# A change to a kernel

A Trainium2 kernel in raw Bass. Each change is traced through the code before it is run; then its result is given, and at the end why.

## The inputs

The reference program's inputs, by name, type and shape:

~~~text
x: float32 [4, 256, 256]
fside_BxSxS_0: float32 [4, 256, 256]
cond_512: float32 [4, 64]
L0_cond_w: float32 [256]
L0_cond_u: float32 [256]
L0_attn_W: float32 [256, 256]
L0_attn_g1: float32 [16]
L0_attn_g2: float32 [16]
L0_attn_g3: float32 [16]
L0_cond2_w: float32 [256]
L0_cond2_u: float32 [256]
L0_ffn_weight: bfloat16 [256, 256]
L0_ffn_bias: bfloat16 [256]
L1_cond_w: float32 [256]
L1_cond_u: float32 [256]
L1_attn_w_q: float32 [256, 256]
L1_attn_w_k: float32 [256, 256]
L1_attn_w_v: float32 [256, 256]
L1_attn_w_o: float32 [256, 256]
L1_cond2_w: float32 [256]
L1_cond2_u: float32 [256]
L1_ffn_w1: float32 [1024, 256]
L1_ffn_w2: float32 [256, 1024]
~~~

## The kernel

This version passes the check below. Parts that the changes do not touch are left out, as marked.

~~~python
from contextlib import ExitStack
import numpy as np
import concourse.bass as bass
from concourse import mybir
ALU = mybir.AluOpType
ACT = mybir.ActivationFunctionType
AX = mybir.AxisListType.X
F32 = mybir.dt.float32
BF16 = mybir.dt.bfloat16
F16 = mybir.dt.float16
UP = 1024.0
FP8 = mybir.dt.float8e4
P = 128
B, T, C = 4, 256, 256
HALF = C // P
TT = T // P
SEG = HALF * T
N = B * SEG
H, D = 16, 16
SLOT = 32
CH = 4
PAIRS = H // 2
LAYERS = 4
HID = 4 * C
EXP30 = float(np.exp(np.float32(30.0)))
ROUND = 12582912.0
EPS_RMS = float(np.finfo(np.float32).eps)
EPS_Q8 = 1e-6
EPS_BIT = 1e-5
BLOCKED = -1e30
QSCALE = float(D) ** -0.5
LOADS = ["ld_k0", "ld_k1", "ld_k2", "ld_k3", "ld_x0", "ld_x1", "ld_x2", "ld_x3", "ld_vec", "ld_cond",
         "ld_ident", "ld_gains", "ld_gcol", "ld_attn0", "ld_ffn0", "ld_attn1", "ld_rope", "ld_w1", "ld_w2"]
STEPS = [
# ... lines 35 to 39 left out
    "gains_done", "ln_bias","qk0_done", "e0_done", "sums_done", "pv0_done", "y0_done", "ytr0_done", "yT0_done",
    "out0_done", "vcols_done", "rows0_done", "turned0_done",
    "amax_done", "w8max_done", "w8bc_done", "w8_done", "xmax_done", "xbc_done", "xq8_done", "ffn0_done", "y8_done",
    "qkproj_done", "vproj_done", "v_ones", "rope_done", "qkp_done", "v1_done", "qtr_done", "qTb_done", "ktr_done",
# ... lines 44 to 49 left out
def build(nc, xT_d, kT_d, vec_d, cond_d, gains_d, gcol_d, attn0_d, ffn0_d, bias0_d, attn1_d, w1_d, w2_d,
          ident_d, rope_d, out_d):
    ctx = ExitStack()
    with ctx:
        def sb(name, shape, dt=F32):
            return ctx.enter_context(nc.sbuf_tensor(name, shape, dt))
        S = {n: ctx.enter_context(nc.semaphore(n)) for n in LOADS + STEPS}
# ... lines 57 to 62 left out
        G = [sb(f"G{l}", [P, N]) for l in range(LAYERS)]
        EU = [sb(f"EU{i}", [P, N]) for i in range(2)]
        DT = [sb(f"DT{i}", [P, N + 8]) for i in range(2)]
        RING = 2
# ... lines 67 to 94 left out
        w8q = sb("w8q", [P, HALF, C], FP8)
        bias8 = sb("bias8", [P, HALF], BF16)
        rope = sb("rope", [P, TT, 2, D])
        kp = sb("kp", [P, 2, 2 * TT * H, SLOT])
        TP = [sb(f"TP{i}", [P, CH, T]) for i in range(4)]
        E = sb("E", [P, 4, 2, 2 * T])
        vt = sb("vt", [P, 3, TT * H, 2 * D])
        rsum = sb("rsum", [P, 2, 4, TT])
        rrec = sb("rrec", [P, 4, 4, TT])
        ytmp = sb("ytmp", [P, TT, 4, D])
        yc = sb("yc", [P, 2, T])
        ytok = sb("ytok", [P, TT, C])
        yT = sb("yT", [P, HALF, T])
        sq = kp[:, 0, TT * H:TT * H + TT * H // 2, :].rearrange("p a b -> p (a b)")
        ss = sb("ss", [P, TT * H])
        rs = sb("rs", [P, TT * H])
        pm = cond[:, 2, 0:B]
        sc8 = cond[:, 2, 8:16]
        wsc = cond[:, 2, 16:24]
        fs = cond[:, 0:2, :].rearrange("p n (a b c) -> p (n a) b c", a=2, b=16)
        def f16(i, half):
            return TP[i][:].rearrange("p c t -> p (c t)").bitcast(F16)[:, half * CH * T:(half + 1) * CH * T] \
                .rearrange("p (c t) -> p c t", c=CH)
        khl, khigh = [f16(i, 0) for i in range(2)], [f16(i, 1) for i in range(2)]
        qhigh, qlow = [f16(2 + i, 0) for i in range(2)], [f16(2 + i, 1) for i in range(2)]
        qT1 = [TP[3], DT[0][:, 0:CH * T].rearrange("p (c t) -> p c t", c=CH)]
        kT1 = [TP[0], TP[1], TP[2]]
        bfv = DT[1][:, 0:2 * CH * T].bitcast(BF16).rearrange("p (n c t) -> p n c t", n=4, c=CH)
        qTb = [bfv[:, 0], bfv[:, 1]]
        kTb = [bfv[:, 2], bfv[:, 3]]
        rot1 = [nf[:, i, :].rearrange("p (h d) -> p h d", d=D) for i in range(2)]
        rot2 = [nb[:, i, :].rearrange("p (h d) -> p h d", d=D) for i in range(2)]
        w1a = G[0][:, :].rearrange("p (h n c) -> p h n c", h=HALF, n=4)
        otile = G[1][:, 0:2 * C].rearrange("p (i c) -> p i c", i=2)
        xq8 = nf[:, 0, :].bitcast(FP8)
        y8 = mv[:, :, :].rearrange("p r c -> p (r c)").bitcast(BF16).rearrange("p (b c) -> p b c", b=B)
        w1f = ek[:, :]
        w2f = ekv[:, :]
        w1q = vf[:, 0:N // 2].bitcast(BF16)
        w2q = vf[:, N // 2:N].bitcast(BF16)
        x3tok = [G[2][:, i * SEG:(i + 1) * SEG].rearrange("p (u c) -> p u c", u=TT) for i in range(B)]
        xrnd = [df[:, i, :].rearrange("p (u c) -> p u c", u=TT) for i in range(2)]
        xqb = [mv[:, i, 0:SEG // 2].bitcast(BF16).rearrange("p (u c) -> p u c", u=TT) for i in range(2)]
        xqT = [db[:, i // 2, (i % 2) * SEG // 2:(i % 2 + 1) * SEG // 2].bitcast(BF16)
               .rearrange("p (u k t) -> p u k t", u=TT, k=HALF) for i in range(B)]
        hrelu = [EU[0][:, i * HID:(i + 1) * HID] for i in range(2)]
        hsq = [EU[1][:, i * HID:(i + 1) * HID] for i in range(2)]
        hqb = [kT[:, i * HID // 2:(i + 1) * HID // 2].bitcast(BF16) for i in range(2)]
        hqT = [kT[:, HID + i * HID // 2:HID + (i + 1) * HID // 2].bitcast(BF16) for i in range(2)]
        PS = ctx.enter_context(nc.psum_tensor("PS", [P, 4, 512], F32))
        PM = ctx.enter_context(nc.psum_tensor("PM", [P, 2, 512], F32))
        PO = ctx.enter_context(nc.psum_tensor("PO", [P, 2, 512], F32))
        def seg(b, lo=0, n=SEG):
            return slice(b * SEG + lo, b * SEG + lo + n)
        def halves(tile):
            return tile[:, 0:N].rearrange("p (b h t) -> p b h t", b=B, h=HALF)
        def wkv_at(n):
            return n // B, n % B, n % RING
        def wkv_slot(p):
            return {0: 0, 3: 1, 6: 2}.get(p % PAIRS, -1)
        def wkv_step(p):
            return B + 3 * (p // PAIRS) + wkv_slot(p)
        def vt_col(buf, row):
            return vt[:, buf, row, :]
        def head_rows(c, g):
            return 4 * c + g
        SLOTS0 = B * PAIRS + 8
        TILES = B * TT
        FFN1_SLOT = [B * PAIRS + 2 + t + (6 if t >= TILES - TT else 0) for t in range(TILES)]
        SLOTS1 = range(-2 * PAIRS, FFN1_SLOT[-1] + 7)
        LEAD = 10
        def max_bank(n):
            return 2 if n >= LEAD or n % 2 == 0 else 0
        def ffn1_tiles(p, lag):
            return [t for t in range(TILES) if FFN1_SLOT[t] + lag == p]
        block = ctx.enter_context(nc.Block())
        @block.sync
        def _(sp):
            for b in range(B):
                sp.dma_start(kT[:, seg(b)], kT_d[:, seg(b)]).then_inc(S[f"ld_k{b}"], 16)
                if b == 0:
                    sp.dma_start(cond[:], cond_d.partition_broadcast(P)).then_inc(S["ld_cond"], 16)
                    sp.dma_start(vec[:], vec_d).then_inc(S["ld_vec"], 16)
            for b in range(B):
                sp.dma_start(xT[:, seg(b)], xT_d[:, seg(b)]).then_inc(S[f"ld_x{b}"], 16)
            sp.dma_start(w0[:], attn0_d).then_inc(S["ld_attn0"], 16)
            sp.dma_start(ident[:], ident_d).then_inc(S["ld_ident"], 16)
            sp.dma_start(gains[:], gains_d.partition_broadcast(P)).then_inc(S["ld_gains"], 16)
            sp.dma_start(gcol[:], gcol_d).then_inc(S["ld_gcol"], 16)
            sp.dma_start(w8[:], ffn0_d).then_inc(S["ld_ffn0"], 16)
            sp.dma_start(bias8[:], bias0_d).then_inc(S["ld_ffn0"], 16)
            sp.dma_start(rope[:], rope_d).then_inc(S["ld_rope"], 16)
            sp.wait_ge(S["a_done"], B)
            sp.dma_start(w1a, attn1_d).then_inc(S["ld_attn1"], 16)
            sp.wait_ge(S["scan_done"], 4 * LAYERS * B)
            sp.wait_ge(S["m_done"], LAYERS * B)
            sp.dma_start(w1f, w1_d).then_inc(S["ld_w1"], 16)
            sp.dma_start(w2f, w2_d).then_inc(S["ld_w2"], 16)
            for t in range(B * TT):
                sp.wait_ge(S["res_done"], t + 1)
                sp.dma_start(out_d[t * P:(t + 1) * P, :], otile[:, t % 2, :]).then_inc(S[f"stored{t % 2}"], 16)
            for i in range(2):
                sp.wait_ge(S[f"stored{i}"], 16 * B * TT // 2)
        @block.gpsimd
        def _(pool):
            count = [0]
            def link(ins):
                count[0] += 1
                ins.then_inc(S["pool_chain"], 1)
                pool.wait_ge(S["pool_chain"], count[0])
            def decay_zero(l):
                pool.wait_ge(S["decay_wide"], l + 1)
                nc.gpsimd.memset(DT[l % 2][:, 0:N + 1:T], 0.0).then_inc(S["decay_tile"], 1)
            def wkv(n):
                l, b, r = wkv_at(n)
                m = EU[l % 2][:, seg(b)]
                pool.wait_ge(S["m_done"], n + 1)
                if n >= RING:
                    pool.wait_ge(S["gate_ready"], n + 1 - RING)
                if n < B:
                    nc.gpsimd.tensor_tensor(mv[:, r], m, vf[:, seg(b)], ALU.mult).then_inc(S["mv_done"], 1)
                else:
                    link(nc.gpsimd.tensor_tensor(mv[:, r], m, vf[:, seg(b)], ALU.mult))
                pool.wait_ge(S["scan_done"], 4 * (n + 1))
                link(nc.gpsimd.tensor_tensor(df[:, r], df[:, r], db[:, r], ALU.add))
                nc.gpsimd.tensor_tensor(df[:, r], df[:, r], m, ALU.add).then_inc(S["den_ready"], 1)
                if n >= B:
                    link(nc.gpsimd.tensor_tensor(nf[:, r], nf[:, r], nb[:, r], ALU.add))
                    nc.gpsimd.tensor_tensor(nf[:, r], nf[:, r], mv[:, r], ALU.add).then_inc(S["num_ready"], 1)
            def v_rows(b):
                pool.wait_ge(S["k0_done"], b + 1)
                if b >= 2:
                    pool.wait_ge(S["pv0_done"], CH * (b - 1))
                nc.gpsimd.tensor_tensor(vt[:, b % 2, :, 0:D], kp[:, b % 2, 0:TT * H, 0:D],
                                        gains[:, 2, None, :].broadcast_to([P, TT * H, D]),
                                        ALU.mult).then_inc(S["v0_done"], 1)
# ... lines 231 to 241 left out
            nc.gpsimd.memset(kp[:, 0], 0.0).then_inc(S["pads_set"], 1)
            wkv(0)
            wkv(1)
            decay_zero(1)
            wkv(2)
            nc.gpsimd.memset(kp[:, 1], 0.0).then_inc(S["pads_set"], 1)
            pool.wait_ge(S["gains_done"], 1)
            v_rows(0)
            wkv(3)
            decay_zero(2)
            nc.gpsimd.memset(ones[:], 1.0).then_inc(S["pads_set"], 1)
            for p in range(B * PAIRS):
                if wkv_slot(p) >= 0:
                    wkv(wkv_step(p))
                if p == 12:
                    decay_zero(3)
# ... lines 258 to 290 left out
        def _(act):
            nc.scalar.preload_act_table_set("exp_and_others")
            def tanh(s, b):
                if s == 0:
                    act.wait_ge(S[f"ld_x{b}"], 16)
                else:
                    act.wait_ge(S["x_done"], B * (s - 1) + b + 1)
                if s == 1:
                    act.wait_ge(S["proj0_done"], b + 1)
                if s == 2:
                    act.wait_ge(S["xq8_done"], b + 1)
                if s == 3:
                    act.wait_ge(S["vproj_done"], b + 1)
                nc.scalar.activation(sg[:, seg(b)], xT[:, seg(b)], ACT.Tanh, scale=0.5).then_inc(S["tanh_done"], 1)
            def eu(l):
                if l >= 2:
                    act.wait_ge(S["den_ready"], B * (l - 1))
                for h in range(HALF):
                    nc.scalar.activation(halves(EU[l % 2])[:, :, h, :], halves(kT)[:, :, h, :], ACT.Exp,
                                         bias=vec[:, 1, l, h:h + 1]).then_inc(S["eu_done"], 1)
            def wkv(n):
                l, b, r = wkv_at(n)
                act.wait_ge(S["den_ready"], n + 1)
                nc.scalar.activation(df[:, r], df[:, r], ACT.Ln, bias=lnmin[:]).then_inc(S["ln_done"], 1)
                act.wait_ge(S["ln_done"], n + 1)
                nc.scalar.activation(df[:, r], df[:, r], ACT.Exp, scale=-1.0).then_inc(S["rec_done"], 1)
            def decay_wide(l):
                act.wait_ge(S["decay_ready"], 1 + LAYERS)
                if l >= 2:
                    act.wait_ge(S["scan_done"], 4 * B * (l - 1))
                nc.scalar.activation(DT[l % 2][:, 0:N].rearrange("p (s t) -> p s t", t=T),
                                     dec[:, l].rearrange("p b h -> p (b h)")[:, :, None]
                                     .broadcast_to([P, B * HALF, T]), ACT.Copy).then_inc(S["decay_wide"], 1)
            for b in range(B):
                act.wait_ge(S[f"ld_k{b}"], 16)
                nc.scalar.activation(ek[:, seg(b)], kT[:, seg(b)], ACT.Exp).then_inc(S["ek_raw"], 1)
                if b == 0:
                    act.wait_ge(S["ld_vec"], 16)
                    nc.scalar.activation(ew[:], vec[:, 0], ACT.Exp).then_inc(S["decay_exp"], 1)
                    act.wait_ge(S["decay_exp"], 1)
                    nc.scalar.activation(dw[:], ew[:], ACT.Exp, scale=-1.0).then_inc(S["decay_exp"], 1)
                    act.wait_ge(S["cond_sum"], 1)
                    nc.scalar.activation(cth[:], csum[:], ACT.Tanh, scale=0.5).then_inc(S["cond_tanh"], 1)
            decay_wide(0)
            eu(0)
            for b in range(B):
                tanh(0, b)
            nc.scalar.preload_act_table_set("natural_log_exp_and_others")
            act.wait_ge(S["ln_bias"], 1)
            wkv(0)
            decay_wide(1)
            eu(1)
            def rms(b):
                act.wait_ge(S["proj0_done"], b + 1)
                if b >= 1:
                    act.wait_ge(S["ss0_done"], b)
                act.wait_ge(S["pads_set"], 2)
                nc.scalar.activation(sq, PM[:, 0, :], ACT.Square).then_inc(S["sq0_done"], 1)
                act.wait_ge(S["ss0_done"], b + 1)
                if b >= 1:
                    act.wait_ge(S["k0_done"], b)
                act.wait_ge(S["pads_set"], 3)
                nc.scalar.activation(rs[:], ss[:], ACT.Ln, scale=1.0 / D, bias=epsc[:]).then_inc(S["rs0_done"], 1)
                act.wait_ge(S["rs0_done"], 2 * b + 1)
                nc.scalar.activation(rs[:], rs[:], ACT.Exp, scale=-0.5).then_inc(S["rs0_done"], 1)
            def kT_copy(b):
                act.wait_ge(S["ktr0_done"], b + 1)
                if b >= 2:
                    act.wait_ge(S["qk0_done"], PAIRS * (b - 1))
                rows = PM[:].rearrange("p k (c t) -> p (k c) t", t=T)
                nc.scalar.activation(khigh[b % 2], rows, ACT.Copy).then_inc(S["kT0_done"], 1)
                nc.scalar.activation(qhigh[b % 2], rows, ACT.Copy, scale=gq[:]).then_inc(S["kT0_done"], 1)
            def yT_copy(b, turned, used, done):
                act.wait_ge(S[turned], b + 1)
                if b >= 1:
                    act.wait_ge(S[used], b)
                nc.scalar.activation(yT[:], PM[:, 1, :].rearrange("p (h t) -> p h t", h=HALF),
                                     ACT.Copy).then_inc(S[done], 1)
            def rows_copy(q, ready, used, done):
                act.wait_ge(S[ready], q + 1)
                if q >= 2:
                    act.wait_ge(S[used], q - 1)
                nc.scalar.activation(yc[:, q % 2], PO[:, q % 2, 0:T], ACT.Copy).then_inc(S[done], 1)
            wkv(1)
            rms(0)
            wkv(2)
            act.wait_ge(S["gains_done"], 1)
            kT_copy(0)
            for p in range(SLOTS0):
                b, j = divmod(p, PAIRS)
                if p < B * PAIRS:
                    act.wait_ge(S["qk0_done"], p + 1)
                    if p >= 4:
                        act.wait_ge(S["pv0_done"], (p - 4) // 2 + 1)
                    nc.scalar.activation(E[:, p % 4], PS[:, 2 * (p % 2):2 * (p % 2) + 2, :], ACT.Exp,
                                         bias=negc[:], scale=escale[:]).then_inc(S["e0_done"], 1)
                if p == 0:
                    wkv(3)
                    decay_wide(2)
                if 1 <= p <= B * PAIRS and wkv_slot(p - 1) >= 0:
                    wkv(wkv_step(p - 1))
                if p % 2 == 0 and 0 <= p // 2 - 2 < B * CH:
                    rows_copy(p // 2 - 2, "pv0_done", "turned0_done", "rows0_done")
                if j == 2 and b + 1 < B:
                    rms(b + 1)
                if j == 5 and b + 1 < B:
                    kT_copy(b + 1)
                if j == 6 and 1 <= b:
                    yT_copy(b - 1, "ytr0_done", "out0_done", "yT0_done")
                if p == 5:
                    eu(2)
                if p == 12:
                    decay_wide(3)
                if p == 14:
                    eu(3)
            for b in range(B):
                tanh(1, b)
            for b in range(B):
                act.wait_ge(S["ffn0_done"], b + 1)
                nc.scalar.activation(y8[:, b], PS[:, b, :], ACT.Copy, scale=sc8[:, 5:6]).then_inc(S["y8_done"], 1)
            def weight_round(n):
                act.wait_ge(S["wscale_done"], 1)
                w = (w1f, w2f)[n]
                nc.scalar.activation(w, w, ACT.Copy, scale=wsc[:, 4 + n:5 + n],
                                     bias=ROUND).then_inc(S["wround_done"], 1)
            def hqT_copy(t):
                act.wait_ge(S["hqtr_done"], t + 1)
                if t >= 2:
                    act.wait_ge(S["ffn1_done"], t - 1)
                nc.scalar.activation(hqT[t % 2], PO[:, 0, :].bitcast(BF16), ACT.Copy,
                                     bias=-128.0).then_inc(S["hqT_done"], 1)
            def square(t):
                act.wait_ge(S["relu_done"], t + 1)
                if t >= 2:
                    act.wait_ge(S["hq_done"], t - 1)
                nc.scalar.activation(hsq[t % 2], hrelu[t % 2], ACT.Square).then_inc(S["sqr_done"], 1)
            def x3_copy(b):
                act.wait_ge(S["tok_done"], b + 1)
                nc.scalar.activation(x3tok[b], PM[:, 1, :].rearrange("p (u c) -> p u c", u=TT),
                                     ACT.Copy).then_inc(S["x3_done"], 1)
            for p in SLOTS1:
                b, j = p // PAIRS, p % PAIRS
                for t in ffn1_tiles(p, 4):
                    hqT_copy(t)
                if j == 0 and b + 2 < B:
                    tanh(2, b + 2)
                if j == 0 and 2 <= b <= B + 1:
                    tanh(3, b - 2)
                if j == 3 and 2 <= b <= B + 1:
                    x3_copy(b - 2)
                for t in ffn1_tiles(p, 1):
                    square(t)
                if 0 <= p < B * PAIRS:
                    if p >= 4:
                        act.wait_ge(S["pv1_done"], (p - 4) // 2 + 1)
                    for i in range(2):
                        act.wait_ge(S["s1_done"], 2 * p + i + 1)
                        nc.scalar.activation(E[:, p % 4, i, 0:384], PS[:, i, 0:384], ACT.Exp,
                                             scale=QSCALE).then_inc(S["e1_done"], 1)
                if p % 2 == 0 and 0 <= p // 2 - 2 < B * CH:
                    rows_copy(p // 2 - 2, "pv1_done", "turned1_done", "rows1_done")
                if j == 1 and b + 2 < B:
                    bb = b + 2
                    if bb == 0:
                        act.wait_ge(S["pv0_done"], B * CH)
                    act.wait_ge(S["vproj_done"], bb + 1)
                    if bb >= 3:
                        act.wait_ge(S["pv1_done"], CH * (bb - 2))
                    nc.scalar.activation(vt[:, bb % 3, :, 0:D], PM[:, 0, :].rearrange("p (h d) -> p h d", d=D),
                                         ACT.Copy).then_inc(S["v1_done"], 1)
                if j == 6 and 1 <= b <= B:
                    yT_copy(b - 1, "ytr1_done", "out1_done", "yT1_done")
                if j == 2 and b + 2 < B:
                    bb = b + 2
# ... lines 465 to 486 left out
        def _(dve):
            count = [0]
            def link(ins):
                count[0] += 1
                ins.then_inc(S["dve_chain"], 1)
                dve.wait_ge(S["dve_chain"], count[0])
            def gate(n):
                l, b, r = wkv_at(n)
                if n < B:
                    link(nc.vector.tensor_tensor(nf[:, r], nf[:, r], nb[:, r], ALU.add))
                    dve.wait_ge(S["mv_done"], n + 1)
                    link(nc.vector.tensor_tensor(nf[:, r], nf[:, r], mv[:, r], ALU.add))
                else:
                    dve.wait_ge(S["num_ready"], n + 1 - B)
                dve.wait_ge(S["rec_done"], n + 1)
                nc.vector.scalar_tensor_tensor(G[l][:, seg(b)], df[:, r], 1e8, nf[:, r], ALU.min, ALU.mult).then_inc(S["gate_ready"], 1)
            def wkv(n):
                l, b, r = wkv_at(n)
                m = EU[l % 2][:, seg(b)]
                if l == 0:
                    dve.wait_ge(S["ek_raw"], b + 1)
                    dve.wait_ge(S["decay_ready"], 1)
                    link(nc.vector.tensor_scalar(vf[:, seg(b)], kT[:, seg(b)], fb[:, b:b + 1], None, ALU.mult))
                    link(nc.vector.tensor_scalar(ek[:, seg(b)], ek[:, seg(b)], EXP30, None, ALU.min))
                    nc.vector.tensor_tensor(ekv[:, seg(b)], ek[:, seg(b)], vf[:, seg(b)],
                                            ALU.mult).then_inc(S["ekv_done"], 1)
                dve.wait_ge(S["eu_done"], HALF * (l + 1))
                nc.vector.scalar_tensor_tensor(m, m, EXP30, ek[:, seg(b)], ALU.min,
                                               ALU.subtract).then_inc(S["m_done"], 1)
                if n >= RING:
                    dve.wait_ge(S["gate_ready"], n + 1 - RING)
                dve.wait_ge(S["decay_tile"], l + 1)
                dve.wait_ge(S["ekv_done"], b + 1)
                fwd = DT[l % 2][:, seg(b)]
                bwd = DT[l % 2][:, seg(b, 1)][:, ::-1]
                for out, src, back in ((df, ek, False), (db, ek, True), (nf, ekv, False), (nb, ekv, True)):
                    s = src[:, seg(b)]
                    nc.vector.tensor_tensor_scan(out[:, r][:, ::-1] if back else out[:, r], bwd if back else fwd,
                                                 s[:, ::-1] if back else s, 0.0, ALU.mult,
                                                 ALU.add).then_inc(S["scan_done"], 1)
                if n >= 1:
                    gate(n - 1)
            def gated(s, b):
                dve.wait_ge(S["tanh_done"], B * s + b + 1)
                dve.wait_ge(S["gate_ready"], B * s + b + 1)
                nc.vector.scalar_tensor_tensor(sg[:, seg(b)], sg[:, seg(b)], 1.0, G[s][:, seg(b)], ALU.add,
                                               ALU.mult).then_inc(S["a_done"], 1)
            def normed(b):
                dve.wait_ge(S["sq0_done"], b + 1)
                nc.vector.tensor_reduce(ss[:], sq.rearrange("p (h d) -> p h d", d=D), AX, ALU.add).then_inc(S["ss0_done"], 1)
                dve.wait_ge(S["rs0_done"], 2 * b + 2)
                dve.wait_ge(S["pads_set"], 3)
                if b >= 2:
                    dve.wait_ge(S["ktr0_done"], b - 1)
                    dve.wait_ge(S["v0_done"], b - 1)
                for n in range(2):
                    ins = nc.vector.scalar_tensor_tensor(kp[:, b % 2, 0:TT * H, n * D:(n + 1) * D],
                                                         PM[:, 0, :].rearrange("p (h d) -> p h d", d=D), UP,
                                                         rs[:, :, None].broadcast_to([P, TT * H, D]),
                                                         ALU.mult, ALU.mult)
                ins.then_inc(S["k0_done"], 1)
            def low_parts(b):
                dve.wait_ge(S["kT0_done"], 2 * b + 2)
                rows = PM[:].rearrange("p k (c t) -> p (k c) t", t=T)
                nc.vector.scalar_tensor_tensor(khl[b % 2], khigh[b % 2], gcol[:, 2:3], rows, ALU.mult,
                                               ALU.add).then_inc(S["qT0_done"], 1)
                nc.vector.scalar_tensor_tensor(qlow[b % 2], rows, gq[:], qhigh[b % 2], ALU.mult,
                                               ALU.subtract).then_inc(S["qT0_done"], 1)
            def residual(done, n, s, b):
                dve.wait_ge(S[done], n)
                nc.vector.tensor_tensor(xT[:, seg(b)], PM[:, 1, :], xT[:, seg(b)], ALU.add).then_inc(S["x_done"], 1)
            dve.wait_ge(S["ld_cond"], 16)
            nc.vector.tensor_reduce(csum[:], cond[:], AX, ALU.add).then_inc(S["cond_sum"], 1)
            wkv(0)
            dve.wait_ge(S["ld_gains"], 16)
            dve.wait_ge(S["ld_gcol"], 16)
            dve.wait_ge(S["cond_sum"], 1)
            link(nc.vector.tensor_tensor(gg, gains[:, 0], gains[:, 1], ALU.mult))
            link(nc.vector.tensor_reduce(gmax[:], gg, AX, ALU.max, apply_absolute_value=True))
            link(nc.vector.tensor_scalar(gmax[:], gmax[:], 1e-30, None, ALU.max))
            nc.vector.tensor_scalar(negc[:], gmax[:], -(D ** 0.5), None, ALU.mult)
            nc.vector.tensor_scalar(escale[:], gmax[:], D ** -0.5 / UP ** 2, None, ALU.mult)
            link(nc.vector.reciprocal(gq[:], gmax[:]))
            link(nc.vector.tensor_scalar(gq[:], gq[:], gcol[:, 0:1], gcol[:, 1:2], ALU.mult, ALU.mult))
            nc.vector.tensor_scalar(gains[:, 2], gains[:, 2], 1 / UP, None, ALU.mult).then_inc(S["gains_done"], 1)
            wkv(1)
            gated(0, 0)
            wkv(2)
            normed(0)
            wkv(3)
            low_parts(0)
            def sums(p):
                q = p // 2
                dve.wait_ge(S["e0_done"], p + 1)
                ins = nc.vector.tensor_reduce(rsum[:, q % 2, 2 * (p % 2):2 * (p % 2) + 2, :],
                                              E[:, p % 4].rearrange("p i (v t) -> p i v t", v=TT), AX, ALU.add)
                ins.then_inc(S["sums_done"], 1)
            def v_over_sums(q):
                b, c = divmod(q, CH)
                dve.wait_ge(S["sums_done"], 2 * q + 2)
                link(nc.vector.reciprocal(rrec[:, q % 4], rsum[:, q % 2]))
                if c == 0:
                    dve.wait_ge(S["v0_done"], b + 1)
                rows = vt[:, b % 2].rearrange("p (v h) e -> p v h e", v=TT)[:, :, 4 * c:4 * c + 4, :]
                nc.vector.tensor_tensor(rows[:, :, :, D:2 * D], rows[:, :, :, 0:D],
                                        rrec[:, q % 4].rearrange("p g v -> p v g")[:, :, :, None]
                                        .broadcast_to([P, TT, 4, D]), ALU.mult).then_inc(S["vcols_done"], 1)
            def group_out(q):
                b, c = divmod(q, CH)
                rows = PO[:, q % 2, T:2 * T].rearrange("p (u g e) -> p u g e", u=TT, g=4)
                dve.wait_ge(S["turned0_done"], q + 1)
                if q >= 1:
                    dve.wait_ge(S["y0_done"], q)
                link(nc.vector.tensor_tensor(ytmp[:], rows[:, :, :, 0:D],
                                             rrec[:, q % 4].rearrange("p g u -> p u g")[:, :, :, None]
                                             .broadcast_to([P, TT, 4, D]), ALU.mult))
                if b >= 1 and c == 0:
                    dve.wait_ge(S["ytr0_done"], b)
                nc.vector.tensor_tensor(ytok[:, :, c * 64:(c + 1) * 64].rearrange("p u (g d) -> p u g d", g=4),
                                        rows[:, :, :, D:2 * D], ytmp[:], ALU.add).then_inc(S["y0_done"], 1)
            for p in range(SLOTS0):
                b, j = divmod(p, PAIRS)
                if p < B * PAIRS and wkv_slot(p) >= 0:
                    wkv(wkv_step(p))
                if p == B * PAIRS:
                    gate(LAYERS * B - 1)
                if 1 <= p <= B * PAIRS:
                    sums(p - 1)
                if p % 2 == 0 and 0 <= p // 2 - 1 < B * CH:
                    v_over_sums(p // 2 - 1)
                if p % 2 == 0 and 0 <= p // 2 - 3 < B * CH:
                    group_out(p // 2 - 3)
                if j == 0 and b + 1 < B:
                    gated(0, b + 1)
                if j == 2 and b + 1 < B:
                    normed(b + 1)
                if j == 5 and b + 1 < B:
                    low_parts(b + 1)
                if j == 7 and b >= 1:
                    residual("out0_done", b, 0, b - 1)
                if p == 2:
                    dve.wait_ge(S["ld_ffn0"], 32)
                    dve.wait_ge(S["ld_ident"], 16)
                    link(nc.vector.tensor_copy(identb[:], ident[:]))
                    nc.vector.tensor_reduce(sc8[:, 0:1], w8[:].rearrange("p h c -> p (h c)"), AX, ALU.max,
                                            apply_absolute_value=True).then_inc(S["w8max_done"], 1)
            for b in range(B):
                gated(1, b)
                dve.wait_ge(S["a_done"], B + b + 1)
                link(nc.vector.tensor_reduce(pm[:, b:b + 1], sg[:, seg(b)], AX, ALU.max, apply_absolute_value=True))
            nc.vector.tensor_reduce(sc8[:, 1:2], pm[:], AX, ALU.max).then_inc(S["xmax_done"], 1)
            dve.wait_ge(S["xbc_done"], 1)
            link(nc.vector.tensor_reduce(sc8[:, 2:4], PM[:, 0, 0:2 * P].rearrange("p (n q) -> p n q", n=2), AX, ALU.max))
            link(nc.vector.tensor_scalar(sc8[:, 2:4], sc8[:, 2:4], EPS_Q8, None, ALU.max))
            link(nc.vector.tensor_tensor(sc8[:, 5:6], sc8[:, 2:3], sc8[:, 3:4], ALU.mult))
            link(nc.vector.reciprocal(sc8[:, 6:8], sc8[:, 2:4]))
            nc.vector.tensor_scalar(w8q[:], w8[:], sc8[:, 6:7], None, ALU.mult,
                                    saturate=False).then_inc(S["w8_done"], 1)
            for b in range(B):
                nc.vector.tensor_scalar(xq8[:, seg(b)], sg[:, seg(b)], sc8[:, 7:8], None,
                                        ALU.mult, saturate=False).then_inc(S["xq8_done"], 1)
            for b in range(B):
                dve.wait_ge(S["y8_done"], b + 1)
                for h in range(HALF):
                    link(nc.vector.tensor_scalar(y8[:, b, h * T:(h + 1) * T], y8[:, b, h * T:(h + 1) * T],
                                                 bias8[:, h:h + 1], None, ALU.add))
                nc.vector.tensor_tensor(xT[:, seg(b)], xT[:, seg(b)], y8[:, b], ALU.add).then_inc(S["x_done"], 1)
            def rotary(b, u):
                ps = PM[:, u, :].rearrange("p (h d) -> p h d", d=D)
                dve.wait_ge(S["qkproj_done"], TT * b + u + 1)
                if b >= 1:
                    dve.wait_ge(S["qkp_done"], 2 * (TT * (b - 1) + u + 1))
                rows, hd = 2 * H, D // 2
                link(nc.vector.tensor_tensor(rot1[u], ps, rope[:, u, 0, None, :].broadcast_to([P, rows, D]), ALU.mult))
                link(nc.vector.tensor_tensor(rot2[u][:, :, 0:hd], ps[:, :, hd:D],
                                             rope[:, u, 1, None, 0:hd].broadcast_to([P, rows, hd]), ALU.mult))
                nc.vector.tensor_tensor(rot2[u][:, :, hd:D], ps[:, :, 0:hd],
                                        rope[:, u, 1, None, hd:D].broadcast_to([P, rows, hd]),
                                        ALU.mult).then_inc(S["rope_done"], 1)
            def negmax(n):
                b, j = divmod(n, PAIRS)
                dve.wait_ge(S["mx_mm_done"], n + 1)
                if j == 0:
                    dve.wait_ge(S["qtr_done"], b + 1)
                for u, (lo, hi) in enumerate(((0, P), (P, 3 * P))):
                    at0 = max_bank(n)
                    nc.vector.tensor_reduce(kp[:, b % 2, u * H + 2 * j:u * H + 2 * j + 2, D], PS[:, at0:at0 + 2, lo:hi], AX,
                                            ALU.max, negate=True).then_inc(S["negmax_done"], 1)
            def heads_out(q):
                b, c = divmod(q, CH)
                rows = PO[:, q % 2, T:2 * T].rearrange("p (u g e) -> p u g e", u=TT, g=4)
                dve.wait_ge(S["turned1_done"], q + 1)
                link(nc.vector.reciprocal(rrec[:, q % 4].rearrange("p g u -> p u g"), rows[:, :, :, D]))
                if b >= 1 and c == 0:
                    dve.wait_ge(S["ytr1_done"], b)
                nc.vector.tensor_tensor(ytok[:, :, c * 64:(c + 1) * 64].rearrange("p u (g d) -> p u g d", g=4),
                                        rows[:, :, :, 0:D],
                                        rrec[:, q % 4].rearrange("p g u -> p u g")[:, :, :, None]
                                        .broadcast_to([P, TT, 4, D]), ALU.mult).then_inc(S["y1_done"], 1)
            def weight_abs():
                dve.wait_ge(S["ld_w1"], 16)
                link(nc.vector.tensor_reduce(wsc[:, 0:1], w1f, AX, ALU.add, apply_absolute_value=True))
                dve.wait_ge(S["ld_w2"], 16)
                nc.vector.tensor_reduce(wsc[:, 1:2], w2f, AX, ALU.add,
                                        apply_absolute_value=True).then_inc(S["wabs_done"], 1)
            def weight_scale():
                dve.wait_ge(S["wsum_done"], 1)
                link(nc.vector.tensor_scalar(wsc[:, 2:4], PO[:, 1, 0:2], 1.0 / (HID * C), EPS_BIT, ALU.mult,
                                             ALU.max))
                nc.vector.reciprocal(wsc[:, 4:6], wsc[:, 2:4]).then_inc(S["wscale_done"], 1)
            def weight_ternary(n):
                w, q = ((w1f, w1q), (w2f, w2q))[n]
                dve.wait_ge(S["wround_done"], n + 1)
                link(nc.vector.tensor_scalar(q, w, -ROUND, 1.0, ALU.add, ALU.min))
                nc.vector.tensor_scalar(q, q, -1.0, None, ALU.max).then_inc(S["wq_done"], 1)
# ... lines 702 to 718 left out
            def xqT_copy(b):
                dve.wait_ge(S["xqtr_done"], b + 1)
                nc.vector.tensor_copy(xqT[b].rearrange("p u k t -> p (u k t)"),
                                      PM[:, 0, 0:SEG // 2].bitcast(BF16)).then_inc(S["xqT_done"], 1)
            def relu(t):
                b, u = divmod(t, TT)
                f = fs[:, b]
                dve.wait_ge(S["hid_done"], t + 1)
                if t >= 2:
                    dve.wait_ge(S["sqr_done"], t - 1)
                nc.vector.tensor_scalar(hrelu[t % 2], PS[:, 2 * (t % 2):2 * (t % 2) + 2, :], 0.0, None, ALU.max,
                                        ALU.max, accum_out=f[:, 6, u:u + 1]).then_inc(S["relu_done"], 1)
            def row_scales(t):
                b, u = divmod(t, TT)
                f = fs[:, b, :, u:u + 1]
                dve.wait_ge(S["relu_done"], t + 1)
                link(nc.vector.tensor_tensor(f[:, 7], f[:, 6], f[:, 6], ALU.mult))
                link(nc.vector.tensor_scalar(f[:, 8], f[:, 7], f[:, 5], EPS_BIT, ALU.mult, ALU.max))
                link(nc.vector.reciprocal(f[:, 9], f[:, 8]))
                link(nc.vector.tensor_scalar(f[:, 10], f[:, 9], f[:, 5], 127.0, ALU.mult, ALU.mult))
                link(nc.vector.tensor_scalar(f[:, 11], f[:, 8], wsc[:, 3:4], 1.0 / 127.0, ALU.mult, ALU.mult))
            def hidden_q(t):
                b, u = divmod(t, TT)
                dve.wait_ge(S["sqr_done"], t + 1)
                if t >= 2:
                    dve.wait_ge(S["hqtr_done"], t - 1)
                nc.vector.tensor_scalar(hqb[t % 2], hsq[t % 2], fs[:, b, 10, u:u + 1], 128.0, ALU.mult,
                                        ALU.add).then_inc(S["hq_done"], 1)
            def final(t):
                b, u = divmod(t, TT)
                dve.wait_ge(S["ffn1_done"], t + 1)
                dve.wait_ge(S["x3_done"], b + 1)
                if t >= 2:
                    dve.wait_ge(S[f"stored{t % 2}"], 16 * (t // 2))
                nc.vector.scalar_tensor_tensor(otile[:, t % 2], PO[:, 1, u * C:(u + 1) * C], fs[:, b, 11, u:u + 1], x3tok[b][:, u],
                                               ALU.mult, ALU.add).then_inc(S["res_done"], 1)
            for p in SLOTS1:
# ... lines 756 to 782 left out
                if j == 7 and 1 <= b <= B:
                    residual("out1_done", b, 2, b - 1)
                if p == 8:
                    weight_abs()
# ... lines 787 to 789 left out
        def _(pe):
            def project0(b):
                pe.wait_ge(S["a_done"], b + 1)
                if b == 0:
                    pe.wait_ge(S["ld_attn0"], 16)
                else:
                    pe.wait_ge(S["qT0_done"], 2 * b)
                for u in range(TT):
                    for k in range(HALF):
                        ins = nc.tensor.matmul(PM[:, 0, u * C:(u + 1) * C], sg[:, seg(b, k * T + u * P, P)],
                                               w0[:, 0, k, :], start=(k == 0), stop=(k == HALF - 1))
                ins.then_inc(S["proj0_done"], 1)
            def turn(b, first, done, wait):
                for s, n in wait:
                    pe.wait_ge(S[s], n)
                for c in range(CH):
                    for u in range(TT):
                        src = kp[:, b % 2, first + u * H + 4 * c:first + u * H + 4 * c + 4, :]
                        at = (c % 2) * T + u * P
                        ins = nc.tensor.transpose(PM[:, c // 2, at:at + P], src.rearrange("p g s -> p (g s)"), ident[:])
                ins.then_inc(S[done], 1)
            def scores0(p):
                b, j = divmod(p, PAIRS)
                c = j // 2
                if j == 0:
                    pe.wait_ge(S["qT0_done"], 2 * b + 2)
                if p >= 2:
                    pe.wait_ge(S["e0_done"], p - 1)
                for u in range(TT):
                    for i in range(2):
                        r = SLOT * (2 * (j % 2) + i)
                        for n, q in enumerate((qhigh, qlow)):
                            ins = nc.tensor.matmul(PS[:, 2 * (p % 2) + i, u * T:(u + 1) * T],
                                                   khl[b % 2][r:r + SLOT, c, u * P:(u + 1) * P],
                                                   q[b % 2][r:r + SLOT, c, :], start=(n == 0), stop=(n == 1))
                ins.then_inc(S["qk0_done"], 1)
            def values0(q):
                b, c = divmod(q, CH)
                pe.wait_ge(S["vcols_done"], q + 1)
                if q >= 2:
                    pe.wait_ge(S["y0_done"], q - 1)
                for v in range(TT):
                    for g in range(4):
                        ins = nc.tensor.matmul(PO[SLOT * g:SLOT * (g + 1), q % 2, 0:T], vt[:, b % 2, v * H + 4 * c + g, :],
                                               E[:, (2 * q + g // 2) % 4, g % 2, v * T:(v + 1) * T],
                                               start=(v == 0), stop=(v == TT - 1))
                ins.then_inc(S["pv0_done"], 1)
            def turn_rows(q, ready, done):
                pe.wait_ge(S[ready], q + 1)
                for u in range(TT):
                    ins = nc.tensor.transpose(PO[:, q % 2, T + u * P:T + (u + 1) * P], yc[:, q % 2, u * P:(u + 1) * P],
                                              ident[:])
                ins.then_inc(S[done], 1)
            def turn_y(b, done, wait):
                for s, n in wait:
                    pe.wait_ge(S[s], n)
                for h in range(HALF):
                    for u in range(TT):
                        ins = nc.tensor.transpose(PM[:, 1, h * T + u * P:h * T + (u + 1) * P],
                                                  ytok[:, u, h * P:(h + 1) * P], ident[:])
                ins.then_inc(S[done], 1)
            def project_out(w, ready, n, done):
                pe.wait_ge(S[ready], n)
                for o in range(HALF):
                    for k in range(HALF):
                        ins = nc.tensor.matmul(PM[:, 1, o * T:(o + 1) * T], w[:, k, o * P:(o + 1) * P], yT[:, k, :],
                                               start=(k == 0), stop=(k == HALF - 1))
                ins.then_inc(S[done], 1)
            project0(0)
            pe.wait_ge(S["ld_ident"], 16)
            turn(0, 0, "ktr0_done", [("k0_done", 1)])
            for p in range(SLOTS0):
                b, j = divmod(p, PAIRS)
                if p < B * PAIRS:
                    scores0(p)
                if p % 2 == 1 and 0 <= (p - 5) // 2 < B * CH:
                    turn_rows((p - 5) // 2, "rows0_done", "turned0_done")
                if p % 2 == 1 and 0 <= (p - 3) // 2 < B * CH:
                    values0((p - 3) // 2)
                if j == 1 and b + 1 < B:
                    project0(b + 1)
                if j == 4 and b + 1 < B:
                    turn(b + 1, 0, "ktr0_done", [("k0_done", b + 2)] + ([("x_done", b - 1)] if b >= 2 else []))
                if j == 5 and b >= 1:
                    turn_y(b - 1, "ytr0_done", [("y0_done", CH * b), ("qT0_done", 2 * min(b + 2, B))])
                if j == 6 and b >= 1:
                    project_out(w0[:, 1], "yT0_done", b, "out0_done")
            pe.wait_ge(S["w8max_done"], 1)
            pe.wait_ge(S["xmax_done"], 1)
            for n in range(2):
                ins = nc.tensor.matmul(PM[:, 0, n * P:(n + 1) * P], sc8[:, n:n + 1].broadcast_to([P, P]), ident[:],
                                       start=True, stop=True)
            ins.then_inc(S["xbc_done"], 1)
            pe.wait_ge(S["w8_done"], 1)
            for b in range(B):
                pe.wait_ge(S["xq8_done"], b + 1)
                for o in range(HALF):
                    for k in range(HALF):
                        ins = nc.tensor.matmul(PS[:, b, o * T:(o + 1) * T], w8q[:, k, o * P:(o + 1) * P],
                                               xq8[:, seg(b, k * T, T)], start=(k == 0), stop=(k == HALF - 1))
                ins.then_inc(S["ffn0_done"], 1)
            def project_qk(b):
                pe.wait_ge(S["a_done"], 2 * B + b + 1)
                if b == 0:
                    pe.wait_ge(S["ld_attn1"], 16)
                if b == 1:
                    pe.wait_ge(S["kT1_done"], 1)
                if b >= 2:
                    pe.wait_ge(S["qT1_done"], b - 1)
                for u in range(TT):
                    for k in range(HALF):
                        ins = nc.tensor.matmul(PM[:, u, :], sg[:, seg(b, k * T + u * P, P)],
                                               w1a[:, k, 0:2, :].rearrange("p n c -> p (n c)"),
                                               start=(k == 0), stop=(k == HALF - 1))
                    ins.then_inc(S["qkproj_done"], 1)
            def project_v(b):
                pe.wait_ge(S["rope_done"], TT * b + 1)
                for u in range(TT):
                    for k in range(HALF):
                        ins = nc.tensor.matmul(PM[:, 0, u * C:(u + 1) * C], sg[:, seg(b, k * T + u * P, P)],
                                               w1a[:, k, 2, :], start=(k == 0), stop=(k == HALF - 1))
                ins.then_inc(S["vproj_done"], 1)
            MASKED, SHIFTED = D + 2, D + 1
            def maxima(n):
                b, j = divmod(n, PAIRS)
                c = j // 2
                if j == 0:
                    pe.wait_ge(S["kTb_done"], b + 1)
                    pe.wait_ge(S["qTb_done"], b + 1)
                if n == 0:
                    pe.wait_ge(S["y8_done"], B)
                elif n >= 2:
                    pe.wait_ge(S["negmax_done"], 2 * (n if n > LEAD else n - 1))
                at0 = max_bank(n)
                q, k = qTb[b % 2], kTb[b % 2]
                for i in range(2):
                    r = SLOT * (2 * (j % 2) + i)
                    for at, u, v, rows in ((0, 0, 0, MASKED), (P, 1, 0, D), (2 * P, 1, 1, MASKED)):
                        ins = nc.tensor.matmul(PS[:, at0 + i, at:at + P], q[r:r + rows, c, u * P:(u + 1) * P],
                                               k[r:r + rows, c, v * P:(v + 1) * P], start=True, stop=True)
                ins.then_inc(S["mx_mm_done"], 1)
            def scores1(p):
                b, j = divmod(p, PAIRS)
                c = j // 2
                if j == 0:
                    pe.wait_ge(S["qT1_done"], b + 1)
                if p == 0:
                    pe.wait_ge(S["y8_done"], B)
                if p == 0:
                    pe.wait_ge(S["negmax_done"], 2 * LEAD)
                q, k = qT1[b % 2], kT1[b % 3]
                for i in range(2):
# ... lines 942 to 977 left out
            def turn_x(b):
                pe.wait_ge(S["xqb_done"], b + 1)
                for u in range(TT):
                    for k in range(HALF):
                        at = (u * HALF + k) * P
                        ins = nc.tensor.transpose(PM[:, 0, 0:SEG // 2].bitcast(BF16)[:, at:at + P],
                                                  xqb[b % 2][:, u, k * P:(k + 1) * P], identb[:])
                ins.then_inc(S["xqtr_done"], 1)
# ... lines 986 to 1001 left out
            def turn_hidden(t):
                pe.wait_ge(S["hq_done"], t + 1)
                if t == 0:
                    pe.wait_ge(S["y1_done"], B * CH)
                if t >= 1:
                    pe.wait_ge(S["hqT_done"], t)
                for k in range(HID // P):
                    ins = nc.tensor.transpose(PO[:, 0, :].bitcast(BF16)[:, k * P:(k + 1) * P],
                                              hqb[t % 2][:, k * P:(k + 1) * P], identb[:])
                ins.then_inc(S["hqtr_done"], 1)
            def down(t):
                u = t % TT
                pe.wait_ge(S["hqT_done"], t + 1)
                if t >= 1:
                    pe.wait_ge(S["res_done"], t)
                for k in range(HID // P):
                    ins = nc.tensor.matmul(PO[:, 1, u * C:(u + 1) * C], hqT[t % 2][:, k * P:(k + 1) * P], w2q[:, k * C:(k + 1) * C],
                                           start=(k == 0), stop=(k == HID // P - 1))
                ins.then_inc(S["ffn1_done"], 1)
# ... lines 1021 to 1062 left out
def _channel_major(a):
    return np.ascontiguousarray(a.transpose(2, 0, 1).reshape(HALF, P, B, T).transpose(1, 2, 0, 3)).reshape(P, N)
def _by_rows(a, k):
    return a.reshape(k, P, -1).transpose(1, 0, 2)
def _rope_tables():
    t = np.arange(T, dtype=np.float32)
    inv = (np.float32(1.0) / np.float32(10000.0) ** (np.arange(0, D, 2, dtype=np.float32) / np.float32(D)))
    f = np.outer(t, inv.astype(np.float32)).astype(np.float32)
    cos, sin = np.cos(f), np.sin(f)
    both = np.stack([np.concatenate([cos, cos], 1), np.concatenate([-sin, sin], 1)], 1)
    return np.ascontiguousarray(both.reshape(TT, P, 2, D).transpose(1, 0, 2, 3).astype(np.float32))
def kernel(x, fside_BxSxS_0, cond_512, L0_cond_w, L0_cond_u, L0_attn_W, L0_attn_g1, L0_attn_g2, L0_attn_g3,
# ... lines 1075 to 1078 left out
    A = np.asarray
# ... lines 1080 to 1103 left out
    args = [nc.dram_tensor("in_" + n, a.shape, mybir.dt.from_np(a.dtype), kind="ExternalInput").ap() for n, a in data.items()]
    out = nc.dram_tensor("out", (B * T, C), F32, kind="ExternalOutput").ap()
# ... lines 1106 to 1109 left out
~~~

## The check

Each version is built for the chip and then run in the instruction-level simulator with its race detector on. The run must end, and the outputs must be finite and agree with the reference within bounds. A version can fail by a data race, a semaphore race, a deadlock, NaN or inf, wrong values, a read of memory that it has not written, or a refusal by the build. The simulator fills memory that was never written with NaN and refuses most reads of bytes that still belong to an earlier tile.

## Change 1, to the kernel above

~~~diff
--- before.py
+++ after.py
@@ -158,7 +158,7 @@
             return vt[:, buf, row, :]
         def head_rows(c, g):
             return 4 * c + g
-        SLOTS0 = B * PAIRS + 8
+        SLOTS0 = B * PAIRS + 9
         TILES = B * TT
         FFN1_SLOT = [B * PAIRS + 2 + t + (6 if t >= TILES - TT else 0) for t in range(TILES)]
         SLOTS1 = range(-2 * PAIRS, FFN1_SLOT[-1] + 7)
@@ -378,6 +378,8 @@
             kT_copy(0)
             for p in range(SLOTS0):
                 b, j = divmod(p, PAIRS)
+                if 2 <= p < B * PAIRS + 2 and wkv_slot(p - 2) >= 0:
+                    wkv(wkv_step(p - 2))
                 if p < B * PAIRS:
                     act.wait_ge(S["qk0_done"], p + 1)
                     if p >= 4:
@@ -387,15 +389,13 @@
                 if p == 0:
                     wkv(3)
                     decay_wide(2)
-                if 1 <= p <= B * PAIRS and wkv_slot(p - 1) >= 0:
-                    wkv(wkv_step(p - 1))
                 if p % 2 == 0 and 0 <= p // 2 - 2 < B * CH:
                     rows_copy(p // 2 - 2, "pv0_done", "turned0_done", "rows0_done")
                 if j == 2 and b + 1 < B:
                     rms(b + 1)
                 if j == 5 and b + 1 < B:
                     kT_copy(b + 1)
-                if j == 6 and 1 <= b:
+                if j == 7 and 1 <= b <= B:
                     yT_copy(b - 1, "ytr0_done", "out0_done", "yT0_done")
                 if p == 5:
                     eu(2)
@@ -606,8 +606,6 @@
                                         rows[:, :, :, D:2 * D], ytmp[:], ALU.add).then_inc(S["y0_done"], 1)
             for p in range(SLOTS0):
                 b, j = divmod(p, PAIRS)
-                if p < B * PAIRS and wkv_slot(p) >= 0:
-                    wkv(wkv_step(p))
                 if p == B * PAIRS:
                     gate(LAYERS * B - 1)
                 if 1 <= p <= B * PAIRS:
@@ -620,10 +618,12 @@
                     gated(0, b + 1)
                 if j == 2 and b + 1 < B:
                     normed(b + 1)
-                if j == 5 and b + 1 < B:
+                if j == 6 and b + 1 < B:
                     low_parts(b + 1)
-                if j == 7 and b >= 1:
-                    residual("out0_done", b, 0, b - 1)
+                if j == 0 and b >= 2:
+                    residual("out0_done", b - 1, 0, b - 2)
+                if p < B * PAIRS and wkv_slot(p) >= 0:
+                    wkv(wkv_step(p))
                 if p == 2:
                     dve.wait_ge(S["ld_ffn0"], 32)
                     dve.wait_ge(S["ld_ident"], 16)
@@ -870,9 +870,9 @@
                     project0(b + 1)
                 if j == 4 and b + 1 < B:
                     turn(b + 1, 0, "ktr0_done", [("k0_done", b + 2)] + ([("x_done", b - 1)] if b >= 2 else []))
-                if j == 5 and b >= 1:
+                if j == 6 and 1 <= b <= B:
                     turn_y(b - 1, "ytr0_done", [("y0_done", CH * b), ("qT0_done", 2 * min(b + 2, B))])
-                if j == 6 and b >= 1:
+                if j == 7 and 1 <= b <= B:
                     project_out(w0[:, 1], "yT0_done", b, "out0_done")
             pe.wait_ge(S["w8max_done"], 1)
             pe.wait_ge(S["xmax_done"], 1)
~~~

### Trace

1. Hunks in order.
- `SLOTS0` 40 → 41: ACT, DVE and PE get slot p=40 (b=5, j=0).
- ACT `wkv`: step of slot s moves from after the exp of p=s+1 to the top of p=s+2 (`df`, `den_ready`, `rec_done`).
- ACT `yT_copy`: j 6 → 7 (reads `PM[:, 1]`, writes `yT`).
- DVE `wkv` moves from the top to the end of its slot (`EU`, `DT`, `df/db/nf/nb`, `G`), after `gated`, `normed`.
- DVE `low_parts`: j 5 → 6 (reads both `PM` banks, `qT0_done`).
- DVE `residual`: j=7 → j=0 of the next batch (`PM[:, 1]`, `xT`, `x_done`).
- PE `turn_y` j 5 → 6, `project_out` j 6 → 7 (`PM[:, 1]`).

2. Slot 40. `p < B * PAIRS` is false. `rows_copy` index 18, `v_over_sums` 19 and `group_out` 17 are all ≥ 16, and the PE calls `turn_rows` and `values0` need odd p. Only `residual("out0_done", 4, 0, 3)` runs. `residual` runs at p=16, 24, 32, 40 for batches 0 to 3, so `x_done` still ends at 4.

3. wkv steps. `wkv_step`: p=0→4, 3→5, 6→6, 8→7, 11→8, 14→9, 16→10, 19→11, 22→12, 24→13, 27→14, 30→15. ACT runs these at the top of p=2, 5, 8, 10, 13, 16, 18, 21, 24, 26, 29, 32. All twelve fall inside `2 <= p < 34`, in order, with `wkv(3)` at p=0 before them.

4. Does `gated` now precede the gate that it needs? `gated(0, b+1)` waits `gate_ready ≥ b+2`.
- p=0: it needs 2. The prologue `wkv(1)`, `wkv(2)`, `wkv(3)` ran gates 0, 1, 2, giving 3.
- p=8: it needs 3, and `wkv(6)` ran gate 5, giving 6.
- p=16: it needs 4, long met.
- p=32: `gate(15)` waits `num_ready ≥ 12` and `rec_done ≥ 16`. ACT `wkv(15)` at the top of p=32 needs `den_ready ≥ 16`, which follows the scans of DVE `wkv(15)` at the end of p=30. No cycle forms.

5. Cycle between DVE `wkv(n)` and ACT? DVE `wkv(n)` at the end of slot s calls `gate(n - 1)`, which waits `rec_done ≥ n`.
- n=4 (end p=0): ACT `wkv(3)` follows exp(0) and needs only `den_ready ≥ 4`, from the prologue scans.
- n=5 (end p=3): ACT `wkv(4)` is at the top of p=2.
- n=7 (end p=8): ACT `wkv(6)` is at the top of p=8 and needs `den_ready ≥ 7` from the DVE scans at the end of p=6. ACT must first pass exp(7), which needs `pv0_done ≥ 2`: `values0(1)`, `vcols_done ≥ 2` from DVE p=4.
- In the other direction, ACT `wkv(4)` at the top of p=2 waits on the DVE end of p=0. DVE p=0 before that holds only `gated(0, 1)`, and `wkv(4)` needs `eu_done ≥ 4` (ACT prologue) and `decay_tile ≥ 2` (Pool `decay_zero(1)`, before Pool `wkv(2)`).
- ACT top of p=5, `wkv(5)`, waits on the DVE end of p=3. DVE p=3 needs `e0_done ≥ 3`, and `normed(1)` at p=2 needs `rms(1)` from ACT p=2. Both are earlier on ACT.
- n=15 (end p=30): ACT `wkv(14)` is at the top of p=29, fed by DVE p=27.
Each ACT step waits on DVE work two slots back, which needs ACT work from earlier slots only.

6. `eu` and decay.
- `eu(2)` at ACT p=5 waits `den_ready ≥ 4`; DVE first needs it at n=8 (p=11).
- `eu(3)` at p=14 waits `den_ready ≥ 8` (n=7, p=8); first use is n=12 (p=22).
- `decay_wide(3)` at p=12 waits `scan_done ≥ 32`, met at DVE p=8.
- Pool `decay_zero(3)` follows Pool `wkv(8)`, fed by DVE p=11. DVE `wkv(9)` (l=2) needs only `decay_tile ≥ 3`.
- `decay_zero(2)` needs `decay_wide(2)` at ACT p=0, which waits `scan_done ≥ 16`, met in the prologue.

7. The `PM` sequence around batch boundary b=1, in PE order:
- p=12: `turn(2)` writes banks 0 and 1, no `x_done` wait. Bank 1 was last read by `low_parts(1)`, covered by `qT0_done ≥ 4` in `project0(2)` at p=9. Bank 0 readers are covered by `k0_done ≥ 3`.
- ACT p=13: `kT_copy(2)` waits `ktr0_done ≥ 3` and `qk0_done ≥ 8`.
- DVE p=14: `low_parts(2)` waits `kT0_done ≥ 6`, so ACT and DVE never read a bank together.
- PE p=14: `turn_y(0)` waits `y0_done ≥ 4` (`group_out(3)`, p=12) and `qT0_done ≥ 6`. DVE p=14 reaches `low_parts` after `sums(13)`, `v_over_sums(6)` and `group_out(4)`.

8. Does `group_out(4)` block there? With c=0, b=1 it has `dve.wait_ge(S["ytr0_done"], b)`, i.e. `ytr0_done ≥ 1`. The slot test is `p // 2 - 3`, so q=4 at p=14. `ytr0_done` is incremented only by `turn_y`, and the first call is `turn_y(0)` at PE p=14 (`j == 6`, b=1). Its second wait is `2 * min(b + 2, B)` = 2·min(3, 4) = 6.

9. Who brings `qT0_done` to 6? `low_parts` adds 2 per call: `low_parts(0)` in the prologue gives 2, `low_parts(1)` at p=6 gives 4, and `low_parts(2)` at p=14 gives 6. In the DVE loop body `group_out(p // 2 - 3)` stands above `low_parts(b + 1)`. So in slot 14 the DVE stream is `group_out(4)` first, `low_parts(2)` after it. The Trainium skill, "PSUM — Partial Sum Buffer", states that the VectorE queue is strict FIFO, so `low_parts(2)` cannot pass the stalled wait. The cycle is:
- DVE in `group_out(4)` waits `ytr0_done ≥ 1`.
- PE in `turn_y(0)` waits `qT0_done ≥ 6`.
- `qT0_done` stays at 4 until DVE leaves `group_out(4)`.
No other printed engine increments either semaphore; the names appear only in `turn_y` and `low_parts`. Before the change `low_parts(2)` ran at p=13, ahead of `group_out(4)` at p=14, which broke the cycle. The hang holds on every schedule.

10. Is anything met earlier, in slots 0 to 13?
- `low_parts(1)` at p=6 follows `group_out(0)` (b=0, no `ytr0_done` wait), which needs `turned0_done ≥ 1` from PE p=5. It writes `khl[1]`, `qlow[1]`, first read by `scores0(8)` behind `qT0_done ≥ 4`.
- `project0(2)` at p=9 overwrites bank 0 behind the same `qT0_done ≥ 4`.
- Ring slots: DVE scans wait `gate_ready ≥ n - 1`, Pool waits `scan_done ≥ 4(n+1)`, ACT waits `den_ready ≥ n+1`. These waits are untouched and order the data whatever the slot.
- `gated` reads `G[0]` behind `gate_ready`.
No unordered access shows before slot 14.

11. Remaining places, never reached. `turn(3)` at p=20 waits `x_done ≥ 1`, from `residual` at p=16, which covers bank 1. `yT_copy(0)` and `project_out` both sit at p=15, chained by `yT0_done`. `residual` at p=16 needs `out0_done ≥ 1` from PE p=15. These close. Pool lines 231 to 241 and 258 to 290 are left out and do not enter the cycle.

12. Weighing. The cycle of step 9 rests on printed lines and is certain at slot 14: DVE stalls on `ytr0_done`, PE on `qT0_done`, and ACT and Pool drain behind them. No race was found ahead of it. The version is expected to fail by deadlock.

Verdict before the run: it deadlocks (chance of passing: 2 in 100).

### Result

The version deadlocked.

~~~text
DeadlockException: Deadlock detected!
simulate(): machine quiescent with 37 timeline(s) still parked — deadlock:
  core 0 I-1300: parked on SemWait { wait: SyncWait { sync_type: semaphore, id: 159, ant_name: Some("ytr0_done"), wait_mode: sem_ge_imm, wait_value: Some(1), wait_reg: None }, receive_overhead_ns: 7 }
  core 0 I-207: parked on SemWait { wait: SyncWait { sync_type: semaphore, id: 132, ant_name: Some("m_done"), wait_mode: sem_ge_imm, wait_value: Some(10), wait_reg: None }, receive_overhead_ns: 8 }
  core 0 I-2380: parked on SemWait { wait: SyncWait { sync_type: semaphore, id: 151, ant_name: Some("qT0_done"), wait_mode: sem_ge_imm, wait_value: Some(6), wait_reg: None }, receive_overhead_ns: 29 }
[cut]
~~~

## Trying a fix

Steps 8 and 9 found it: I-1300 is `group_out(4)` on `ytr0_done` 1, I-2380 `turn_y(0)` on `qT0_done` 6. I-207, `m_done` 10, is Pool `wkv(9)` starved. Slot 6 and its wait stay; `low_parts` must precede `group_out`. Slot 22 repeats this with `group_out(8)`.

~~~diff
--- before.py
+++ after.py
@@ -611,4 +611,6 @@
                 if 1 <= p <= B * PAIRS:
                     sums(p - 1)
+                if j == 6 and b + 1 < B:
+                    low_parts(b + 1)
                 if p % 2 == 0 and 0 <= p // 2 - 1 < B * CH:
                     v_over_sums(p // 2 - 1)
@@ -619,6 +621,4 @@
                 if j == 2 and b + 1 < B:
                     normed(b + 1)
-                if j == 6 and b + 1 < B:
-                    low_parts(b + 1)
                 if j == 0 and b >= 2:
                     residual("out0_done", b - 1, 0, b - 2)
~~~

`low_parts(2)` now needs only ACT's `kT_copy(2)` of slot 13, which needs nothing from DVE slot 14. It raises `qT0_done` to 6, `turn_y(0)` runs, and `group_out(4)` follows. Slot 22 closes alike. `PM` bank 1 stays guarded by `qT0_done` and `x_done`. The remaining risk is a Pool wait in the left-out lines or a fault after slot 14 that the hang hid; the printed waits show neither. Chance of passing: 88 in 100.

The patched version passed the check.

The run confirms that `low_parts` above `group_out` ends the hang, `group_out(8)` included; the patched version was not run on a chip. The patch cures the fault. It also puts the `kT0_done` wait ahead of `v_over_sums(6)`, which the cycle did not call for; by the printed waits, just above `group_out` would also serve (not run). "needs only ACT's `kT_copy(2)`" omits `sums(13)`, still ahead, which waits for `e0_done` at 14, also from ACT slot 13. The sentence on `PM` bank 1 omits `y0_done`: no `x_done` wait stands between `residual(1)` and `turn_y(2)`, and what holds `turn_y(2)` back is `y0_done` at 12, raised by `group_out(11)`, which follows `residual(1)` on DVE.

## Why change 1 failed

An instruction cannot pass a wait ahead of it on its own engine, so a call that feeds another engine must stand above any wait that can be met only by what that engine does after it is fed. In the original kernel `low_parts(2)` ran at p=13, a slot before `group_out(4)`. The Trainium skill, "Debugging Trainium Hangs", names unsatisfiable semaphore waits as a cause of hangs, so a chip would hang too (not run).

The trace in hindsight. Steps 8 and 9 decided it, and both hold on the two waits and the count of 4. One clause of step 9 is false as written: "the names appear only in `turn_y` and `low_parts`" overlooks the waits in `group_out`, `project0`, `scores0` and the `yT_copy` call. It holds for increments in the printed lines; left-out lines could not be checked, and the parked waits settle that no other increment met either wait. The pass of the patched version supports steps 10 and 11: the other moves of the change brought no race or hang in the check once this order was mended.

To carry over. When a call moves to another slot of a hand-scheduled loop, list the calls now above it in that slot on the same engine, and follow each of their waits through the other engines to see whether it needs the moved call's increment.
